# A change to a kernel

A Trainium2 kernel in raw Bass. Each change is traced through the code before it is run; then its result is given, and at the end why.

## The inputs

The reference program's inputs, by name, type and shape:

~~~text
x: float32 [8, 256, 256]
ctx_1024: float32 [8, 256, 256]
L0_xattn_Wq: float32 [256, 256]
L0_xattn_bq: float32 [256]
L0_xattn_Wk: float32 [256, 256]
L0_xattn_bk: float32 [256]
L0_xattn_Wv: float32 [256, 256]
L0_xattn_bv: float32 [256]
L0_xattn_Wo: float32 [256, 256]
L0_xattn_bo: float32 [256]
L0_ffn_router_w1: float32 [256, 128]
L0_ffn_router_w2: float32 [128, 16]
L0_ffn_w1: float32 [16, 256, 512]
L0_ffn_w2: float32 [16, 256, 512]
L0_ffn_w3: float32 [16, 512, 256]
L1_xattn_Wq: float32 [1024, 256]
L1_xattn_bq: float32 [1024]
L1_xattn_Wk: float32 [1024, 256]
L1_xattn_bk: float32 [1024]
L1_xattn_Wv: float32 [1024, 256]
L1_xattn_bv: float32 [1024]
L1_xattn_Wo: float32 [256, 1024]
L1_ffn_router_w: float32 [8, 256]
L1_ffn_w1: float32 [256, 3072]
L1_ffn_w2: float32 [3072, 256]
L2_ffn_ln_gamma: float32 [256]
L2_ffn_ln_beta: float32 [256]
L2_ffn_fc1_q: int32 [256, 1024]
L2_ffn_fc1_scales: float32 [2, 1024]
L2_ffn_fc1_bias: float32 [1024]
L2_ffn_fc2_q: int32 [1024, 256]
L2_ffn_fc2_scales: float32 [8, 256]
L2_ffn_fc2_bias: float32 [256]
L3_xattn_in_proj_weight: float32 [768, 256]
L3_xattn_in_proj_bias: float32 [768]
L3_xattn_out_proj_weight: float32 [256, 256]
L3_xattn_out_proj_bias: float32 [256]
L3_ffn_weight: float32 [256, 256]
L3_ffn_bias: float32 [256]
~~~

## The kernel

This version passes the check below. Parts that the changes do not touch are left out, as marked.

~~~python
from contextlib import ExitStack
import concourse.bass as bass
from concourse import mybir
P = 128
F32 = mybir.dt.float32
F32R = mybir.dt.float32r
I32 = mybir.dt.int32
U32 = mybir.dt.uint32
ALU = mybir.AluOpType
ACT = mybir.ActivationFunctionType
AX = mybir.AxisListType
B, S, D = 8, 256, 256
TILES = B * S // P
KC = D // P
TB = S // P
EPS = 1e-5
BANK = 512
def first(n):
    return isinstance(n, int) and n == 0
# ... lines 20 to 24 left out
def norm_stats(nc, dve, src, sem, buf, tile0, n, count, at=0):
    for j in range(n):
        last = nc.vector.bn_stats(buf.stats[:, at + j, :], src[:, tile0 + j, :])
# ... lines 28 to 31 left out
        last = nc.vector.bn_aggr(buf.mv[:, at + j, :], buf.stats[:, at + j, :])
# ... lines 33 to 35 left out
def norm_rstd(nc, pool, chip, sem, buf, n, count, at=0):
    pool.wait_ge(sem["veps"], count + 1)
    nc.gpsimd.tensor_tensor(buf.rstd[:, at:at + n], buf.veps[:, at:at + n], chip.minus_half[:, 0:n], ALU.pow).then_inc(sem["rstd"], 1)
def norm_apply(nc, dve, src, sem, buf, tile0, n, count, out, sem_out, at=0):
    dve.wait_ge(sem["rstd"], count + 1)
    for j in range(n):
        last = nc.vector.tensor_scalar(out[:, j, :], src[:, tile0 + j, :], buf.mv[:, at + j, 0:1], buf.rstd[:, at + j:at + j + 1],
                                       ALU.subtract, ALU.mult)
    last.then_inc(sem_out, 1)
def early_norms(nc):
    at = -(-nc.sbuf_base // 32) * 32
    buf, words = Bufs(), 0
# ... lines 48 to 63 left out
    buf.words = words
# ... lines 65 to 70 left out
    norm_apply(nc, dve, chip.x, sem, chip.early, g * GT, GT, g, chip.early.hn[:, g * GT:(g + 1) * GT, :], sem["hn"], g * GT)
# ... lines 72 to 85 left out
def norm_buffers(nc, ctx, stage, n):
    buf = Bufs()
    buf.stats = ctx.enter_context(nc.sbuf_tensor(f"{stage}_stats", [P, n, 6], F32))
    buf.mv = ctx.enter_context(nc.sbuf_tensor(f"{stage}_mv", [P, n, 2], F32))
    buf.veps = ctx.enter_context(nc.sbuf_tensor(f"{stage}_veps", [P, n], F32))
    buf.rstd = ctx.enter_context(nc.sbuf_tensor(f"{stage}_rstd", [P, n], F32))
    return buf
def wide_front(nc, chip, ctx, stage):
    p = Bufs()
# ... lines 95 to 101 stand in the diff
def head_attention(nc, chip, stage, w, prefetch, p):
    H, HD = 16, 64
    SCALE = HD ** -0.5
    E = H * HD
    NCH = E // P
    HPC = P // HD
    NU = NCH * TB
    NB = 2
    NPROB = 4
    NPB = 2
    LAG = 3
    CPR = BANK // S
    NKQ = NCH // CPR
    NV = TB * E // BANK
    STEP = {"hT": 6, ("k", 0): 7, ("q", 0): 8, ("k", 1): 10, ("q", 1): 11, ("v", 0): 12, ("k", 2): 13, ("v", 1): 14, ("q", 2): 15,
            ("k", 3): NU + 1, ("q", 3): NU + 2, ("v", 2): NU + LAG, ("v", 3): NU + LAG + 1}
    rounds = list(STEP)
    early = ["hT", ("q", 0)]
    FIRST_STEP = {("q", 1): 0, ("k", 2): 1, ("q", 2): 2, ("k", 3): 3, ("q", 3): 4}
# ... lines 121 to 129 stand in the diff
    def rows(h):
        return (slice(0, HD), slice(HD, P)) if h % 2 == 0 else (slice(HD, P), slice(0, HD))
    COPIES = {"k": 6, "q": 4}
    def rounds_at(s, b, more, delay=0):
# ... lines 134 to 141 stand in the diff
        def pb(name, shape):
            return ctx.enter_context(nc.psum_tensor(f"{stage}_{name}", shape, F32))
        nb = norm_buffers(nc, ctx, stage, TB)
        hn = sb("hn", [P, TB, D])
        hT_hi, hT_lo = sb("hT_hi", [P, KC, S], F32R), sb("hT_lo", [P, KC, S], F32R)
        ctxT, ctx_hi, ctx_lo = p.ctxT, p.ctx_hi, p.ctx_lo
        fresh = {what: [sb(f"{what}_fresh_{n}", [P, CPR, S], F32R) for n in ("hi", "lo")] for what in "kq"}
# ... lines 149 to 151 left out
        vb = sb("vb", [P, TB, E])
        prob = sb("prob", [P, NPROB, 2, S])
        probT = sb("probT", [P, 2, KC, 2, S])
        oT_hi = sb("oT_hi", [P, NCH, TB, P], F32R)
        oT_lo_late = sb("oT_lo", [P, NCH - w.oT_early, TB, P], F32R)
        nmax = sb("nmax", [P, NPROB, 2])
        rsum = sb("rsum", [P, NPROB, 2])
        rinv = sb("rinv", [P, NPROB, 2])
# ... lines 160 to 162 left out
        ps_p = [pb(f"proj{i}", [P, BANK]) for i in range(NPB)]
        ahead = dict(zip(p.rounds, (p.banks[i] for i in (2, 3, 4, 5, 0, 1))))
        assert nc.sbuf_base <= p.at
# ... lines 166 to 180 stand in the diff
            return ps_p[order(f).index(name) % NPB]
        def projected(f, name):
# ... lines 183 to 189 stand in the diff
            if name == "hT":
# ... lines 191 to 197 stand in the diff
        block = ctx.enter_context(nc.Block())
        @block.sync
        def _(sp):
            def context(f):
                if not first(f):
                    sp.wait_ge(sem["ctx_lo"], f)
                for kc in range(KC):
                    sp.dma_start(ctxT[:, kc, :], chip.ctxT_dram[kc * P:(kc + 1) * P, bass.ds(f * S, S)]).then_inc(sem["ctx"], 16)
# ... lines 206 to 209 left out
            def place(f, what, i, parts=("hi", "lo")):
                sp.wait_ge(sem[what + "_lo"], f * NCH + (i + 1) * CPR)
                hi, lo = fresh[what]
                for half in range(2):
                    own, other = rows(half)
                    heads = slice(2 * CPR * i + half, 2 * CPR * (i + 1), 2)
# ... lines 216 to 223 stand in the diff
                    if s == LAG + 2 and part is not None:
# ... lines 225 to 230 stand in the diff
            places(0, True)
            n = prefetch.beside(sp, sem["wload"])
            for b in range(1, B - 1):
# ... lines 234 to 240 stand in the diff
        def _(pe):
            def claim(f, name):
                r = order(f).index(name)
                if r >= NPB:
                    pe.wait_ge(*consumed(f, order(f)[r - NPB]))
                elif not first(f):
                    last_of_bank = order(f - 1)[r::NPB][-1]
                    pe.wait_ge(*consumed(f - 1, last_of_bank))
                    if r == OUT:
                        after(pe, sem["xadd"], f - 1)
                return ps_p[r % NPB]
            def front(f, name):
                if name == "hT":
                    pe.wait_ge(sem["hn"], f + 1)
                else:
                    if name == ("k", 0) or first(f) and name == ("k", 2):
                        pe.wait_ge(sem["ctx_lo"], f + 1)
                    if name == ("q", 0):
                        pe.wait_ge(sem["hT_lo"], f + 1)
                    W, W_hi, W_lo = weights[name[0]]
# ... lines 261 to 281 left out
            def scores(b, u):
# ... lines 283 to 286 left out
                after(pe, sem["prob"], b * NU + u + 1 - NB)
# ... lines 288 to 291 left out
                last.then_inc(sem["score"], 1)
            def transposes(b, u):
                pe.wait_ge(sem["probn"], b * NU + u + 1)
                after(pe, sem["probT"], b * NU + u - 1)
                for i in range(2):
                    for kc in range(KC):
                        last = nc.tensor.transpose(ps_T[u % 2][:, kc, i, :], prob[:, u % NPROB, i, kc * P:(kc + 1) * P], chip.ident[:, :])
# ... lines 299 to 305 stand in the diff
                after(pe, sem["oT_lo"], b * NCH + c - 1)
                for kc in range(KC):
                    for i in range(2):
                        at = (2 * c + i) * HD
                        last = nc.tensor.matmul(ps_o[c % 2][i * HD:(i + 1) * HD, :], vb[:, kc, at:at + HD], probT[:, c % 2, kc, i, :],
                                                start=(kc == 0), stop=(kc == KC - 1))
                last.then_inc(sem["pv"], 1)
            def output(b):
# ... lines 314 to 321 stand in the diff
                        passes = (oT_hi[:, c, qt, :], w.Wo_hi), (oT_hi[:, c, qt, :], w.Wo_lo), (oT_lo(c)[:, qt, :], w.Wo_hi)
                        for n, (o, wt) in enumerate(passes):
                            last = nc.tensor.matmul(ps_p[OUT][:, qt * D:(qt + 1) * D], o, wt[:, c, :],
                                                    start=(c == 0 and n == 0), stop=(c == NCH - 1 and n == len(passes) - 1))
                last.then_inc(sem["out"], 1)
            def batch(b, more):
                for s in range(NU):
                    scores(b, s)
                    if s >= LAG:
                        transposes(b, s - LAG)
                    elif not first(b):
                        transposes(b - 1, NU + s - LAG)
                    if s == OUT_STEP and not first(b):
                        output(b - 1)
                    if s > LAG and (s - LAG) % TB == 0:
                        weighted_values(b, (s - LAG) // TB - 1)
                    elif s <= LAG and (NU + s - LAG) % TB == 0 and not first(b):
                        weighted_values(b - 1, (NU + s - LAG) // TB - 1)
                    for name, f in rounds_at(s, b, more):
                        front(f, name)
            for name in early:
                front(0, name)
# ... lines 344 to 353 stand in the diff
                if u % TB == 0:
# ... lines 355 to 357 left out
        def _(dve):
            def context_low(f):
                dve.wait_ge(sem["ctx_hi"], f + 1)
                nc.vector.tensor_tensor(ctx_lo[:, :, :], ctxT[:, :, :], ctx_hi[:, :, :].bitcast(F32), ALU.subtract).then_inc(sem["ctx_lo"], 1)
            def hT_low(f):
                dve.wait_ge(sem["hT_hi"], f + 1)
                nc.vector.tensor_tensor(hT_lo[:, :, :], bank(f, "hT")[:, :].rearrange("p (k s) -> p k s", k=KC), hT_hi[:, :, :].bitcast(F32),
                                        ALU.subtract).then_inc(sem["hT_lo"], 1)
# ... lines 366 to 386 left out
                dve.wait_ge(sem["score"], b * NU + u + 1)
                nc.vector.tensor_reduce(nmax[:, u % NPROB, :], ps_score[u % NB][:, :, :], AX.X, ALU.max, negate=True).then_inc(sem["nmax"], 1)
            def normalise(b, u):
                dve.wait_ge(sem["prob"], b * NU + u + 1)
                nc.vector.reciprocal(rinv[:, u % NPROB, :], rsum[:, u % NPROB, :]).then_inc(sem["rinv"], 1)
                dve.wait_ge(sem["rinv"], b * NU + u + 1)
                for i in range(2):
                    last = nc.vector.tensor_scalar(prob[:, u % NPROB, i, :], prob[:, u % NPROB, i, :], rinv[:, u % NPROB, i:i + 1], None, ALU.mult)
                last.then_inc(sem["probn"], 1)
            def low_output(b, c):
                dve.wait_ge(sem["oT"], b * NCH + c + 1)
                nc.vector.scalar_tensor_tensor(oT_lo(c), ps_o[c % 2][:, :].rearrange("p (q s) -> p q s", q=TB), w.bv[:, c:c + 1], oT_hi[:, c, :, :].bitcast(F32),
                                               ALU.add, ALU.subtract).then_inc(sem["oT_lo"], 1)
# ... lines 400 to 402 left out
                nc.vector.tensor_tensor(xt, xt, ps_p[OUT][:, :].rearrange("p (j d) -> p j d", j=TB), ALU.add).then_inc(sem["xadd"], 1)
            def batch(b, more):
                for s in range(NU):
                    largest(b, s)
                    for name, f in rounds_at(s, b, more, delay=1):
                        read_round(f, name)
                    if s >= 1:
                        normalise(b, s - 1)
                    elif not first(b):
                        normalise(b - 1, NU - 1)
                    if s > LAG + 1 and (s - 1 - LAG) % TB == 0:
                        low_output(b, (s - 1 - LAG) // TB - 1)
                    elif s <= LAG + 1 and (NU + s - 1 - LAG) % TB == 0 and not first(b):
                        low_output(b - 1, (NU + s - 1 - LAG) // TB - 1)
                    if more and s == 0:
                        if first(b):
                            for back in chip.x_back[1:]:
                                dve.wait_ge(back, 16)
                        norm_stats(nc, dve, chip.x, sem, nb, (b + 1) * TB, TB, b + 1)
                    if more and s == 2:
                        norm_apply(nc, dve, chip.x, sem, nb, (b + 1) * TB, TB, b + 1, hn, sem["hn"])
                    if s == OUT_STEP + 1 and not first(b):
                        add(b - 1)
                    if not more and s == NU - 3:
                        for what in "kq":
                            dve.wait_ge(*placed(B - 1, what, NKQ - 1))
                        early_stats(nc, dve, chip, e_sem, 0)
                    if not more and s == NU - 1:
                        early_apply(nc, dve, chip, e_sem, 0)
                    if more and s == CTX_STEP:
                        context_low(b + 1)
            dve.wait_ge(chip.x_back[0], 16)
            norm_stats(nc, dve, chip.x, sem, nb, 0, TB, 0)
            read_round(0, ("k", 0))
# ... lines 437 to 446 stand in the diff
                    low_output(B - 1, (s - 1 - LAG) // TB - 1)
                if s == NU + 1:
# ... lines 449 to 455 left out
        def _(act):
# ... lines 457 to 463 stand in the diff
                nc.scalar.copy(hT_hi[:, :, :], bank(f, "hT")[:, :].rearrange("p (k s) -> p k s", k=KC)).then_inc(sem["hT_hi"], 1)
            def high_part(what, f, c):
                act.wait_ge(*projected(f, (what, c // CPR)))
                ps, o = bank(f, (what, c // CPR)), c % CPR
                if o == 0:
                    if c > 0:
                        act.wait_ge(*placed(f, what, c // CPR - 1))
# ... lines 471 to 481 left out
                act.wait_ge(sem["nmax"], b * NU + u + 1)
# ... lines 483 to 485 left out
                last.then_inc(sem["prob"], 1)
            def keep_probT(b, u):
                c, hh, qt = unit(u)
                act.wait_ge(sem["T"], b * NU + u + 1)
                if qt == 0:
                    after(act, sem["pv"], b * NCH + c - 1)
                nc.scalar.copy(probT[:, c % 2, :, :, qt * P:(qt + 1) * P], ps_T[u % 2][:, :, :, :]).then_inc(sem["probT"], 1)
            def keep_output(b, c):
                act.wait_ge(sem["pv"], b * NCH + c + 1)
                nc.scalar.activation(oT_hi[:, c, :, :], ps_o[c % 2][:, :].rearrange("p (q s) -> p q s", q=TB), ACT.Identity,
                                     bias=w.bv[:, c:c + 1]).then_inc(sem["oT"], 1)
            def batch(b, more):
                for s in range(NU):
                    for name, f in rounds_at(s, b, more, delay=1):
                        read_round(f, name)
                    if s >= LAG:
                        keep_probT(b, s - LAG)
                    elif not first(b):
                        keep_probT(b - 1, NU + s - LAG)
                    exponentials(b, s)
                    if s > LAG and (s - LAG) % TB == 0:
                        keep_output(b, (s - LAG) // TB - 1)
                    elif s <= LAG and (NU + s - LAG) % TB == 0 and not first(b):
                        keep_output(b - 1, (NU + s - LAG) // TB - 1)
                    if more and s == CTX_STEP:
                        context_high(b + 1)
# ... lines 512 to 516 left out
            def place_first_queries():
                act.wait_ge(sem["q_hi"], CPR)
                for half in range(2):
                    own, other = rows(half)
                    act.dma_start(q2[own, slice(half, 2 * CPR, 2), :].bitcast(F32),
                                  fresh["q"][0][own, :, :].bitcast(F32)).then_inc(placed(0, "q", 0)[0], 16)
            def keep_first_v(i):
                act.wait_ge(*projected(0, ("v", i)))
                half, j = divmod(i, TB)
# ... lines 526 to 530 left out
            for i in range(1, NV):
                keep_first_v(i)
            read_round(0, ("q", 0))
# ... lines 534 to 543 stand in the diff
                if u % TB == 0:
                    keep_output(B - 1, u // TB - 1)
        @block.gpsimd
        def _(pool):
            chip.sems.clear_last_stage(nc)
            norm_rstd(nc, pool, chip, sem, nb, TB, 0)
            norm_rstd(nc, pool, chip, sem, nb, TB, 1)
# ... lines 551 to 557 stand in the diff
def narrow_head_attention(nc, chip, stage, w, prefetch, late=(), x_rest=(), linear=None, out=None, start=(), ready=None):
    H, HD = 16, 16
    SCALE = HD ** -0.5
    E = H * HD
    NCH = E // P
    NPAIR = H // 2
    NT = B * NPAIR
    PPU = 4
# ... lines 566 to 570 left out
    RING = 4
    NPT = 4
    NO = 4
    NV = 3
    NPROJ = 3
    LAG = 7
    HALF = 64
    K1, K2 = 3 * HD, 3 * HD + 2
    STRIP = 2 * HD
# ... lines 580 to 595 left out
    BLOCK, TOP, TINY = 32, 7.5, 1e-30
# ... lines 597 to 620 left out
        def sb(name, shape, dt=F32):
            return ctx.enter_context(nc.sbuf_tensor(f"{stage}_{name}", shape, dt))
# ... lines 623 to 630 left out
            hn = sb("hn", [P, TB, D])
            hT_hi, hT_lo = sb("hT_hi", [P, KC, S], F32R), sb("hT_lo", [P, KC, S], F32R)
            ctxT = sb("ctxT", [P, KC, S])
            ctx_hi, ctx_lo = sb("ctx_hi", [P, KC, S], F32R), sb("ctx_lo", [P, KC, S], F32R)
# ... lines 635 to 639 left out
        vb = sb("vb", [P, NV, TB, H, STRIP])
        probT = sb("probT", [P, NPT, 2, KC, S])
        osb = sb("osb", [P, NO, S])
        on = sb("on", [P, 2, TB, P])
        oT = sb("oT", [P, NCH, TB, P])
        nmax = sb("nmax", [P, 2, TB, 2 * PPU])
        m_hi, m_lo = (sb(n, [2 * PPU, 2, S], F32R) for n in ("m_hi", "m_lo"))
        rinv = sb("rinv", [P, 2, 2 * TB * PPU])
# ... lines 648 to 662 left out
        sem = {**stage_semaphores(nc, chip, stage, " ".join(name for name in names.split() if name not in made)), **made}
        l_sem = {name: sem["l_" + name] for name in "stats aggr veps rstd hn".split()} if linear else None
        e_sem = {name: sem["e_" + name] for name in "stats aggr veps rstd hn".split()} if start else None
        projected = {"hT": "hTp", "q": "qp", "k": "kp", "v": "vp", "mT": "mTp", "OT": "OTp", "BT": "BTp", "out": "outp", "XT": "XTp", "lin": "linp"}
        consumed = {"hT": "hT_lo", "q": "q_lo", "k": "k_lo", "v": "vb", "mT": "m_lo", "OT": "on", "BT": "oT", "out": "xadd", "XT": "kept", "lin": "l_xadd"}
# ... lines 668 to 678 left out
                after(sp, sem["ctx_lo"], f)
                for kc in range(KC):
                    sp.dma_start(ctxT[:, kc, :], chip.ctxT_dram[kc * P:(kc + 1) * P, f * S:(f + 1) * S]).then_inc(sem["ctx"], 16)
# ... lines 682 to 729 left out
                    pe.wait_ge(sem["hn"], n + 1)
# ... lines 731 to 736 left out
                        pe.wait_ge(sem["W_lo"], "kqv".index(kind) + 1)
# ... lines 738 to 741 left out
                        pe.wait_ge(sem["ctx_lo"], n + 1)
# ... lines 743 to 751 left out
                    pe.wait_ge(sem["nmax"], 2 * PPU * (n + 1))
# ... lines 753 to 761 left out
                    pe.wait_ge(sem["on"], n + 1)
# ... lines 763 to 776 left out
                        pe.wait_ge(sem["late"], 16 * len(late))
                    pe.wait_ge(sem["oT"], NCH * (n + 1))
# ... lines 779 to 791 left out
                        pe.wait_ge(sem["nmax"], 2 * (T - 1) + i + 1)
# ... lines 793 to 810 left out
                    last_s.then_inc(sem["score"], 1)
# ... lines 812 to 816 left out
                    pe.wait_ge(sem["vb"], f + 1)
# ... lines 818 to 823 left out
                last.then_inc(sem["pv"], 1)
# ... lines 825 to 836 left out
                dve.wait_ge(sem["W_hi"], "kqv".index(kind) + 1)
                if kind == "q":
                    nc.vector.tensor_scalar(w.bq, w.bq, SCALE, None, ALU.mult).then_inc(sem["bq"], 1)
                    nc.vector.scalar_tensor_tensor(lo, W, SCALE, hi[:, :, :].bitcast(F32), ALU.mult, ALU.subtract).then_inc(sem["W_lo"], 1)
                else:
                    nc.vector.tensor_tensor(lo, W, hi[:, :, :].bitcast(F32), ALU.subtract).then_inc(sem["W_lo"], 1)
            def hT_low(f):
                dve.wait_ge(sem["hT_hi"], f + 1)
                nc.vector.tensor_tensor(hT_lo[:, :, :], bank("hT", f)[:, :].rearrange("p (k s) -> p k s", k=KC),
                                        hT_hi[:, :, :].bitcast(F32), ALU.subtract).then_inc(sem["hT_lo"], 1)
# ... lines 847 to 1172 left out
def expert_choice_ffn(nc, chip, stage, w, prefetch, heads, p):
    E, CAP, FF = 16, 64, 512
    RH = 128
    NF = FF // P
    SLOTS = B * CAP // P
    SN = SLOTS * P
# ... lines 1179 to 1181 left out
    with ExitStack() as ctx:
        def sb(name, shape, dt=F32):
            return ctx.enter_context(nc.sbuf_tensor(f"{stage}_{name}", shape, dt))
# ... lines 1185 to 1191 left out
        prob = sb("prob", [P, S])
        nmax = sb("nmax", [P, 1])
        rsum = sb("rsum", [P, 1])
        rinv = sb("rinv", [P, 1])
# ... lines 1196 to 1204 left out
        rows = hn[:, 0:2 * SLOTS, :].rearrange("p (q s) d -> p q s d", q=2)
        z = hn[:, 2 * SLOTS:4 * SLOTS, :].rearrange("p (q s) d -> p q s d", q=2)
        rowsT_hi, rowsT_lo = (sb(f"rowsT_{n}", [P, KC, SN], F32R) for n in ("hi", "lo"))
        gate = sb("gate", [P, 2, SN])
        y = sb("y", [P, 2, SN])
        y_hi = sb("y_hi", [P, NF, SN], F32R)
# ... lines 1211 to 1232 stand in the diff
                sp.dma_start(chip.h_rows.rearrange("(t p) d -> p t d", p=P)[:, g * GT:(g + 1) * GT, :],
                             hn[:, g * GT:(g + 1) * GT, :]).then_inc(sem["saved"], 16)
            sp.dma_start(chip.x_rows.rearrange("(t p) d -> p t d", p=P), chip.x[:, :, :]).then_inc(sem["x_saved"], 16)
            def load(e):
# ... lines 1237 to 1242 stand in the diff
            for kc in range(KC):
                sp.dma_start(p.ctxT[:, kc, :], chip.ctxT_dram[kc * P:(kc + 1) * P, 0:S]).then_inc(p.sem["ctx"], 16)
            sp.wait_ge(sem["saved"], 16 * GROUPS)
            sp.wait_ge(sem["added"], GATHERS * (E - 1))
# ... lines 1247 to 1250 left out
        def _(pe):
# ... lines 1252 to 1324 left out
                    logits(g - 2)
# ... lines 1326 to 1333 stand in the diff
                pair_of(i, True)
            pair_of(E // 2 - 1, False)
# ... lines 1336 to 1342 stand in the diff
                    for n, (c, W, kc) in enumerate(passes):
                        last = nc.tensor.matmul(ps[:, :], c[:, kc, j * P:(j + 1) * P], W[:, kc, half * BANK:(half + 1) * BANK],
                                                start=(n == 0), stop=(n == len(passes) - 1))
                else:
                    passes = [(W, c, kc) for W, c in ((W_hi, p.ctx_hi), (W_hi, p.ctx_lo), (W_lo, p.ctx_hi)) for kc in range(KC)]
# ... lines 1348 to 1357 left out
        def _(dve):
# ... lines 1359 to 1392 left out
            def low_weights(e, q, n):
                dve.wait_ge(sem["W_hi"], 3 * e + n + 1)
                nc.vector.tensor_tensor(matrix(W_lo[q], n), matrix(w.raw, n), matrix(W_hi[q], n).bitcast(F32), ALU.subtract).then_inc(sem["W_lo"], 1)
# ... lines 1396 to 1427 left out
            def heads_low(n):
                what, kc = HEAD_PIECES[n]
                W, W_hi, W_lo = (m[:, kc, :] for m in heads[what])
                dve.wait_ge(sem["heads_hi"], n + 1)
                if what == "q":
                    nc.vector.scalar_tensor_tensor(W_lo, W, heads["scale"], W_hi.bitcast(F32), ALU.mult, ALU.subtract).then_inc(sem["heads_lo"], 1)
                else:
                    nc.vector.tensor_tensor(W_lo, W, W_hi.bitcast(F32), ALU.subtract).then_inc(sem["heads_lo"], 1)
            def pair_of(i, more):
                for q in range(2):
# ... lines 1438 to 1442 left out
                    if more:
                        dve.wait_ge(sem["rows_due"], 3 + 2 * e)
                        nc.vector.tensor_copy(next_token[:, q, :], token[:, :, bass.ds(e + 2, 1)].rearrange("p s e -> p (s e)"))
                    if last_expert:
                        context_low()
# ... lines 1448 to 1461 stand in the diff
            pair_of(0, True)
            with dve.Fori(1, E // 2 - 1) as i:
# ... lines 1464 to 1466 left out
        def _(act):
# ... lines 1468 to 1497 left out
                high(e, NF - 1)
# ... lines 1499 to 1505 stand in the diff
            def context_high():
                act.wait_ge(p.sem["ctx"], 16 * KC)
                nc.scalar.copy(p.ctx_hi[:, :, :], p.ctxT[:, :, :]).then_inc(p.sem["ctx_hi"], 1)
# ... lines 1509 to 1525 left out
                high_weights(0, 0, g - 1)
# ... lines 1527 to 1532 stand in the diff
                pair_of(i, True)
            pair_of(E // 2 - 1, False)
        @block.gpsimd
        def _(pool):
# ... lines 1537 to 1549 left out
            def pair_of(i, more):
                for q in range(2):
# ... lines 1552 to 1559 left out
                    pool.wait_ge(sem["rows_due"], done)
                    if more:
                        gather(q)
                    after(pool, sem["added"], GATHERS * e)
# ... lines 1564 to 1571 stand in the diff
            rows_of(scatter_row, 0).then_inc(sem["rows_due"], 1)
            pool.wait_ge(sem["rows_due"], 3)
            pool.wait_ge(sem["saved"], 16 * GROUPS)
            gather(0)
            gather(1)
            pool.wait_ge(sem["x_saved"], 16)
# ... lines 1578 to 1581 left out
        def sb(name, shape, dt=F32):
            return ctx.enter_context(nc.sbuf_tensor(f"{stage}_{name}", shape, dt))
# ... lines 1584 to 1794 left out
GT = 4
GN = GT * P
GROUPS = TILES // GT
def quantised_front(nc, chip, ctx, stage, w):
    q = Bufs()
    F = 1024
    NF = F // P
    def sb(name, shape, dt=F32):
        return ctx.enter_context(nc.sbuf_tensor(f"{stage}_{name}", shape, dt))
# ... lines 1804 to 1830 left out
    def low_weights(dve, n):
        dve.wait_ge(sem["W_hi"], n + 1)
        nc.vector.tensor_tensor(q.W_lo[n][:, :, :], q.W[n][:, :, :], q.W_hi[n][:, :, :].bitcast(F32), ALU.subtract).then_inc(sem["W_lo"], 1)
# ... lines 1834 to 1860 left out
def narrow_front(nc, chip, stage, w, even, even_parts, odd_parts):
    p = Bufs()
    E, NCH, RING, PPU, HD, HALF = D, D // P, 4, 4, 16, 64
# ... lines 1864 to 1985 left out
        def sb(name, shape, dt=F32):
            return ctx.enter_context(nc.sbuf_tensor(f"{stage}_{name}", shape, dt))
# ... lines 1988 to 2166 left out
        def sb(name, shape, dt=F32):
            return ctx.enter_context(nc.sbuf_tensor(f"{stage}_{name}", shape, dt))
# ... lines 2169 to 2348 left out
            def low_weights(n):
                dve.wait_ge(sem["W_hi"], n + 1)
                raw, hi, lo = piece(n)
                nc.vector.tensor_tensor(lo, raw, hi.bitcast(F32), ALU.subtract).then_inc(sem["W_lo"], 1)
# ... lines 2353 to 2554 left out
def load_heads(a, prefix, E, at, parts, high=None):
# ... lines 2556 to 2566 left out
    narrow = E == D
# ... lines 2568 to 2571 left out
    if not narrow:
# ... lines 2573 to 2576 left out
        w.oT_lo = [bare[:, i:i + D].rearrange("p (q s) -> p q s", q=TB) for i in (*range(0, E, D), E + 32)]
        w.oT_early = len(w.oT_lo)
    rows = lambda name: a[prefix + name].rearrange("(k p) e -> p k e", p=P)
# ... lines 2580 to 2587 stand in the diff
            sp.dma_start(dst, src).then_inc(sem, 16)
        sp.wait_ge(sem, 16 * len(dmas))
    return w, fetch
def load_quantised(a, at, parts):
# ... lines 2592 to 2599 left out
    def fetch(sp, sem, dmas):
        for dst, src in dmas:
            sp.dma_start(dst, src).then_inc(sem, 16)
        return len(dmas)
# ... lines 2604 to 2609 left out
def load_choice(a, at, parts):
    w = Weights()
    FF = 512
    words = 3 * KC * FF
    w.raw = at[:, 0:words]
    w.low = [parts[:, (1 + q) * words:(2 + q) * words] for q in range(2)]
    w.high = parts[:, 3 * words:4 * words]
# ... lines 2617 to 2628 stand in the diff
    NF = a["L1_W1"].shape[1] // P
    w.W1_hi = high[:, 0:KC * NF * P].rearrange("p (k f) -> p k f", k=KC)
# ... lines 2631 to 2636 left out
    def fetch(sp, sem, dmas):
        for dst, src in dmas:
            sp.dma_start(dst, src).then_inc(sem, 16)
        return len(dmas)
# ... lines 2641 to 2655 left out
    def fetch(sp, sem):
        sp.dma_start(w.W, a["L3_W"].rearrange("(o p) d -> p o d", p=P)).then_inc(sem, 16)
        sp.dma_start(w.bias, a["L3_bias"].partition_broadcast(P)).then_inc(sem, 16)
        return 2
    return w, fetch
def build(nc, a, out):
    with ExitStack() as ctx:
        def sb(name, shape, dt=F32):
            return ctx.enter_context(nc.sbuf_tensor(name, shape, dt))
# ... lines 2665 to 2674 left out
        chip.pair_rows = nc.dram_tensor("pair_rows", (2 * B * S + P, D), F32).ap()
        chip.y_rows = nc.dram_tensor("y_rows", (2 * B * S + (2 * TILES + 7) * P, D), F32).ap()
# ... lines 2677 to 2694 left out
        def fetch_pairs(queue, f):
            for i in range(2):
                half = chip.y_rows[i * B * S:(i + 1) * B * S, :].rearrange("(t p) d -> p t d", p=P)
                queue.dma_start(chip.pair_out[:, i, f * TB:(f + 1) * TB, :], half[:, f * TB:(f + 1) * TB, :]).then_inc(chip.y_back[f], 16)
        chip.fetch_pairs = fetch_pairs
        w1, fetch1 = load_choice(a, area_odd, odd_parts)
# ... lines 2701 to 2703 left out
        w0, fetch0 = load_heads(a, "L0_", 256, area_even, even_parts)
        w2, fetch2 = load_heads(a, "L1_", 1024, area_even, even_parts, odd_parts)
        w6, fetch6 = load_heads(a, "L3_", 256, area_even, even_parts)
        chip.stage_base = nc.sbuf_base
        x_tiles = a["x"].rearrange("(t p) d -> p t d", p=P)
# ... lines 2709 to 2720 stand in the diff
                  lambda: quantised_ffn(nc, chip, "f5", w5, fetch6, front5(), front6()),
                  lambda: narrow_head_attention(nc, chip, "a6", w6, fetch7, linear=w7, out=out, ready=front6())]
        ahead = []
        behind, between = [], ExitStack()
        def front2():
            if not behind:
                behind.append(wide_front(nc, chip, between, "a2f"))
            return behind[0]
# ... lines 2729 to 2798 left out
~~~

## The check

Each version is built for the chip and then run in the instruction-level simulator with its race detector on. The run must end, and the outputs must be finite and agree with the reference within bounds. A version can fail by a data race, a semaphore race, a deadlock, NaN or inf, wrong values, a read of memory that it has not written, or a refusal by the build. The simulator fills memory that was never written with NaN and refuses most reads of bytes that still belong to an earlier tile.

## Change 1, to the kernel above

~~~diff
--- before.py
+++ after.py
@@ -95,7 +95,9 @@
     p.at = (nc.sbuf_usable_end - 3 * 4 * KC * S) // 32 * 32
     p.ctxT, p.ctx_hi, p.ctx_lo = (nc.alloc_sbuf_tensor_at(f"{stage}_{name}", [P, KC, S], dt, offset=p.at + 4 * KC * S * i)
                                   for i, (name, dt) in enumerate((("ctxT", F32), ("ctx_hi", F32R), ("ctx_lo", F32R))))
-    p.sem = {name: nc.alloc_semaphore(name=f"{stage}_{name}") for name in "ctx ctx_hi ctx_lo ahead".split()}
+    p.sem = {name: nc.alloc_semaphore(name=f"{stage}_{name}") for name in "ctx ctx_hi ctx_lo ahead v_stored".split()}
+    p.staged = range(1, 5)
+    p.v_dram = nc.dram_tensor(f"{stage}_values", (len(p.staged) * P, TB * 4 * D), F32).ap()
     p.rounds = [("k", 0), ("v", 0), ("v", 1), ("k", 1), ("v", 2), ("v", 3)]
     p.banks = [ctx.enter_context(nc.psum_tensor(f"{stage}_bank{i}", [P, BANK], F32)) for i in range(6)]
     return p
@@ -121,9 +123,12 @@
     first_rounds = early + list(FIRST_STEP)
     OUT_STEP = LAG + 2
     CTX_STEP = LAG + 3
+    VALUES_STEP = LAG + NCH + 1
     OUT = len(rounds) % NPB
-    PER = [len(rounds[k::NPB]) for k in range(NPB)]
-    FEWER = [len(rounds[k::NPB]) - len(first_rounds[k::NPB]) for k in range(NPB)]
+    without_v = [name for name in rounds if name[0] != "v"]
+    SPLIT_V = [f for f in range(B) if f not in p.staged]
+    def order(f):
+        return first_rounds if f == 0 else without_v if f in p.staged else rounds
     def unit(u):
         c, qt = divmod(u, TB)
         return c, (2 * c, 2 * c + 1), qt
@@ -134,8 +139,8 @@
         if first(b):
             own = [name for name in first_rounds if name in FIRST_STEP and FIRST_STEP[name] + delay == s]
         else:
-            own = [name for name in rounds if STEP[name] + delay == NU + s]
-        return [(name, b) for name in own] + [(name, b + 1) for name in rounds if more and STEP[name] + delay == s]
+            own = [name for name in order(b) if STEP[name] + delay == NU + s]
+        return [(name, b) for name in own] + [(name, b + 1) for name in (order(b + 1) if more else ()) if STEP[name] + delay == s]
     with ExitStack() as ctx:
         def sb(name, shape, dt=F32):
             return ctx.enter_context(nc.sbuf_tensor(f"{stage}_{name}", shape, dt))
@@ -166,15 +171,13 @@
         sb("first_context", [P, (nc.sbuf_usable_end - nc.sbuf_base) // 4 - 8])
         sem = stage_semaphores(nc, chip, stage,
                    "stats aggr veps rstd hn zeros proj0 proj1 out hT_hi hT_lo k_hi k_lo "
-                   "q_hi q_lo vb score nmax prob rinv probn T probT pv oT oT_lo Wo_hi Wo_lo xadd wload x x_rest "
+                   "q_hi q_lo vb v_back score nmax prob rinv probn T probT pv oT oT_lo Wo_hi Wo_lo xadd wload x x_rest "
                    "k_placed0 k_placed1 k_placed2 k_placed3 q_placed0 q_placed1 q_placed2 q_placed3 e_stats e_aggr e_veps e_rstd e_hn")
         chip.sems.this_stage += p.sem.values()
         sem.update(p.sem)
         e_sem = {name: sem["e_" + name] for name in "stats aggr veps rstd hn".split()}
         weights = {"k": (w.WkT, w.Wk_hi, w.Wk_lo), "q": (w.WqT, w.Wq_hi, w.Wq_lo), "v": (w.WvT, w.Wv_hi, w.Wv_lo)}
         proj = (sem["proj0"], sem["proj1"])
-        def order(f):
-            return first_rounds if first(f) else rounds
         def bank(f, name):
             if first(f) and name in ahead:
                 return ahead[name]
@@ -183,7 +186,7 @@
             if first(f) and name in ahead:
                 return sem["ahead"], p.rounds.index(name) + 1
             r = order(f).index(name)
-            return proj[r % NPB], f * PER[r % NPB] + r // NPB + 1 - (0 if first(f) else FEWER[r % NPB])
+            return proj[r % NPB], sum(len(order(g)[r % NPB::NPB]) for g in range(f)) + r // NPB + 1
         def placed(f, what, i):
             return sem[f"{what}_placed{i}"], 16 * COPIES[what] * (f + 1)
         def consumed(f, name):
@@ -191,7 +194,7 @@
                 return sem["hT_lo"], f + 1
             what, i = name
             if what == "v":
-                return sem["vb"], f * NV + i + 1
+                return sem["vb"], SPLIT_V.index(f) * NV + i + 1
             return sem[what + "_lo"], f * NCH + (i + 1) * CPR
         def oT_lo(c):
             return w.oT_lo[c] if c < w.oT_early else oT_lo_late[:, c - w.oT_early, :, :]
@@ -216,8 +219,17 @@
                     copies = [(k_hi, own, hi), (k_hi, other, hi), (k_lo, own, lo)] if what == "k" else [(q2, own, hi), (q2, other, lo)]
                     for to, at, part in copies if len(parts) == 2 else copies[1:]:
                         sp.dma_start(to[at, heads, :].bitcast(F32), part[own, :, :].bitcast(F32)).then_inc(placed(f, what, i)[0], 16)
+            def fetch_values(f, half):
+                sp.wait_ge(sem["pv"], (f - 1) * NCH + (half + 1) * NCH // 2)
+                values = p.v_dram[p.staged.index(f) * P:(p.staged.index(f) + 1) * P, :].rearrange("p (j e) -> p j e", j=TB)
+                at = slice(half * BANK, (half + 1) * BANK)
+                sp.dma_start(vb[:, :, at], values[:, :, at]).then_inc(sem["v_back"], 16)
             def places(b, more, part=None):
                 for s in range(NU):
+                    if s == VALUES_STEP and b + 1 in p.staged:
+                        fetch_values(b + 1, 0)
+                    if s == LAG + 1 and b in p.staged:
+                        fetch_values(b, 1)
                     for name, f in rounds_at(s, b, more, delay=1):
                         if name != "hT" and name[0] != "v":
                             place(f, *name)
@@ -225,6 +237,7 @@
                         prefetch.part(sp, sem["wload"], part)
                     if s == CTX_STEP and b + 2 < B:
                         context(b + 2)
+            sp.wait_ge(p.sem["v_stored"], 16 * NV * len(p.staged))
             place(0, "k", 0)
             place(0, "q", 0, parts=("lo",))
             place(0, "k", 1)
@@ -234,7 +247,7 @@
                 places(b, True, b - 1 if b - 1 < prefetch.early_parts else None)
             n += prefetch.early_parts
             places(B - 1, False)
-            sp.wait_ge(sem["vb"], B * NV)
+            sp.wait_ge(sem["vb"], len(SPLIT_V) * NV)
             n += prefetch.behind(sp, sem["wload"])
             sp.wait_ge(sem["wload"], 16 * n)
         @block.tensor
@@ -299,7 +312,11 @@
                 last.then_inc(sem["T"], 1)
             def weighted_values(b, c):
                 if c % (NCH // 2) == 0:
-                    pe.wait_ge(sem["vb"], b * NV + (1 if c == 0 else 2) * TB)
+                    halves = 1 if c == 0 else 2
+                    if b in p.staged:
+                        pe.wait_ge(sem["v_back"], 16 * (2 * p.staged.index(b) + halves))
+                    else:
+                        pe.wait_ge(sem["vb"], SPLIT_V.index(b) * NV + halves * TB)
                 if first(b) and c == 1:
                     pe.wait_ge(*consumed(0, ("k", 1)))
                 pe.wait_ge(sem["probT"], b * NU + TB * (c + 1))
@@ -314,8 +331,8 @@
                 pe.wait_ge(sem["oT_lo"], (b + 1) * NCH)
                 if first(b):
                     pe.wait_ge(sem["Wo_lo"], 1)
-                held = rounds[OUT::NPB][-1]
-                pe.wait_ge(*consumed(b + 1 if not isinstance(b, int) or b < B - 1 else b, held))
+                of = min(b + 1, B - 1)
+                pe.wait_ge(*consumed(of, order(of)[OUT::NPB][-1]))
                 after(pe, sem["xadd"], b)
                 for qt in range(TB):
                     for c in range(NCH):
@@ -344,10 +361,8 @@
             pe.wait_ge(sem["zeros"], 2)
             pe.wait_ge(sem["vb"], NV)
             pe.wait_ge(*consumed(0, ("k", 0)))
-            batch(0, True)
-            with pe.Fori(1, B - 1) as b:
-                batch(b, True)
-            batch(B - 1, False)
+            for b in range(B):
+                batch(b, b + 1 < B)
             for u in range(NU - LAG, NU + 1):
                 if u < NU:
                     transposes(B - 1, u)
@@ -437,10 +452,8 @@
             norm_apply(nc, dve, chip.x, sem, nb, 0, TB, 0, hn, sem["hn"])
             for name in [*early, ("k", 1)]:
                 read_round(0, name)
-            batch(0, True)
-            with dve.Fori(1, B - 1) as b:
-                batch(b, True)
-            batch(B - 1, False)
+            for b in range(B):
+                batch(b, b + 1 < B)
             normalise(B - 1, NU - 1)
             for s in range(NU, NU + LAG + 2):
                 if (s - 1 - LAG) % TB == 0:
@@ -457,7 +470,7 @@
             def context_high(f):
                 act.wait_ge(sem["ctx"], 16 * KC * (f + 1))
                 if not first(f):
-                    act.wait_ge(*projected(f - 1, ("v", NV - 1)))
+                    act.wait_ge(*projected(f - 1, ("v", NV - 1) if f > 1 and f - 1 not in p.staged else ("k", NKQ - 1)))
                 nc.scalar.copy(ctx_hi[:, :, :], ctxT[:, :, :]).then_inc(sem["ctx_hi"], 1)
             def hT_high(f):
                 act.wait_ge(*projected(f, "hT"))
@@ -534,10 +547,8 @@
             place_first_queries()
             zeros(1)
             read_round(0, ("k", 1))
-            batch(0, True)
-            with act.Fori(1, B - 1) as b:
-                batch(b, True)
-            batch(B - 1, False)
+            for b in range(B):
+                batch(b, b + 1 < B)
             for u in range(NU - LAG, NU + 1):
                 if u < NU:
                     keep_probT(B - 1, u)
@@ -551,7 +562,7 @@
             nc.gpsimd.tensor_copy(w.Wo_hi, w.WoT).then_inc(sem["Wo_hi"], 1)
             pool.wait_ge(sem["Wo_hi"], 1)
             nc.gpsimd.tensor_tensor(w.Wo_lo, w.WoT, w.Wo_hi.bitcast(F32), ALU.subtract).then_inc(sem["Wo_lo"], 1)
-            with pool.Fori(2, B) as f:
+            for f in range(2, B):
                 norm_rstd(nc, pool, chip, sem, nb, TB, f)
             for g in range(chip.early_groups):
                 early_rstd(nc, pool, chip, e_sem, g)
@@ -1211,22 +1222,33 @@
         y_lo = sb("y_lo", [P, NF, SN], F32R)
         W_hi = [w.high, sb("W_hi", [P, 3 * KC * FF], F32R)[:, :]]
         W_lo = w.low
+        Wv_hi = sb("Wv_hi", [P, KC, 4 * D], F32R)
+        split = lambda words: words.rearrange("p (k s) -> p k s", k=KC)
+        raw_context = [split(area[:, 0:2, :].rearrange("p i s -> p (i s)")[:, h * KC * S:(h + 1) * KC * S]) for area in (gate, y) for h in range(2)]
+        context_hi, context_lo = ([split(area[:, n, :]) for n in range(NF)] for area in (y_hi, y_lo))
+        V_SLOTS, V_BANKS, V_BEFORE = 8, 4, 10
+        values = [(f, half, t) for f in p.staged for half in range(2) for t in range(TB)]
+        staging = hT[:, :, :].rearrange("p k t -> p (k t)")
         ps_T, ps_gate, ps_value = p.banks[0:2], p.banks[2:4], p.banks[4:6]
         ps_z = [pb(f"z{i}", [P, 2, D]) for i in range(2)]
         ps_hidden, ps_logit, ps_slot = ps_gate[0], ps_z[0], ps_T[0]
         sem = stage_semaphores(nc, chip, stage,
                    "stats aggr veps rstd hn hTp hT hidden routerT logit top next nmax exp slotp slot "
-                   "saved x_saved heads_hi heads_lo rows_due gathered0 gathered1 rowsTp rowsT up gate y y_hi y_lo rowsT_lo W_hi W_lo down weighted added wload raw")
+                   "saved x_saved v_context v_hi v_context_hi v_lo v_context_lo v_ready v_kept heads_hi heads_lo rows_due gathered0 gathered1 rowsTp rowsT up gate y y_hi y_lo rowsT_lo W_hi W_lo down weighted added wload raw")
         gathered = (sem["gathered0"], sem["gathered1"])
         def matrix(words, n):
             return words[:, n * KC * FF:(n + 1) * KC * FF].rearrange("p (k f) -> p k f", k=(KC, KC, NF)[n])
         def three(a_hi, a_lo, b_hi, b_lo):
             return (a_hi, b_hi), (a_hi, b_lo), (a_lo, b_hi)
         ahead = [p.banks[i] for i in (2, 3, 4, 5, 0, 1)]
-        HEAD_PIECES = [(what, kc) for what in "kvq" for kc in range(KC)]
+        HEAD_PIECES = [(what, kc) for what in "kqv" for kc in range(KC)]
         block = ctx.enter_context(nc.Block(no_gpsimd_drain=True))
+        v_banks = [ps_value[0], ps_value[1], ps_gate[1], ps_z[1][:, :, :].rearrange("p i d -> p (i d)")]
         @block.sync
         def _(sp):
+            for n, f in enumerate(p.staged):
+                for kc in range(KC):
+                    sp.dma_start(raw_context[n][:, kc, :], chip.ctxT_dram[kc * P:(kc + 1) * P, f * S:(f + 1) * S]).then_inc(sem["v_context"], 16)
             for g in range(GROUPS):
                 if g >= E_G:
                     sp.wait_ge(sem["hn"], g - E_G + 1)
@@ -1237,6 +1259,12 @@
                 sp.wait_ge(sem["W_lo"], 3 * e)
                 sp.dma_start(w.raw, chip.experts_dram[bass.ds(e * P, P), :]).then_inc(sem["raw"], 16)
             load(1)
+            for n, (f, half, t) in enumerate(values):
+                sp.wait_ge(sem["v_kept"], n + 1)
+                rows_of_batch = slice(p.staged.index(f) * P, (p.staged.index(f) + 1) * P)
+                at = t * 4 * D + half * BANK
+                slot = n % V_SLOTS
+                sp.dma_start(p.v_dram[rows_of_batch, at:at + BANK], staging[:, slot * BANK:(slot + 1) * BANK]).then_inc(p.sem["v_stored"], 16)
             prefetch(sp, sem["wload"])
             with sp.Fori(2, E) as e:
                 load(e)
@@ -1326,8 +1354,28 @@
             hidden(GROUPS - 1)
             logits(GROUPS - 2)
             logits(GROUPS - 1)
+            def value_round(n):
+                f, half, t = values[n]
+                h = p.staged.index(f)
+                if n == 0:
+                    pe.wait_ge(sem["v_lo"], KC)
+                pe.wait_ge(sem["v_context_lo"], h + 1)
+                if n >= V_BANKS:
+                    pe.wait_ge(sem["v_kept"], n - V_BANKS + 1)
+                _, _, Wv_lo = heads["v"]
+                hi, lo = context_hi[h], context_lo[h]
+                passes = [(c, W, kc) for c, W in ((hi, Wv_hi), (hi, Wv_lo), (lo, Wv_hi)) for kc in range(KC)]
+                for i, (c, W, kc) in enumerate(passes):
+                    last = nc.tensor.matmul(v_banks[n % V_BANKS][:, :], c[:, kc, t * P:(t + 1) * P], W[:, kc, half * BANK:(half + 1) * BANK],
+                                            start=(i == 0), stop=(i == len(passes) - 1))
+                last.then_inc(sem["v_ready"], 1)
+            for n in range(V_BEFORE):
+                value_round(n)
             transpose_slots()
+            for n in range(V_BEFORE, len(values)):
+                value_round(n)
             pe.wait_ge(sem["slot"], 4)
+            pe.wait_ge(sem["v_kept"], len(values))
             transpose_rows(0, 0, 0)
             pair_of(0, True)
             with pe.Fori(1, E // 2 - 1) as i:
@@ -1336,7 +1384,10 @@
             def round_ahead(name, ps):
                 what, i = name
                 W, W_hi, W_lo = heads[what]
-                pe.wait_ge(sem["heads_lo"], KC * (1 + "kv".index(what)))
+                if what == "k":
+                    pe.wait_ge(sem["heads_lo"], KC)
+                else:
+                    W_hi = Wv_hi
                 if what == "v":
                     half, j = divmod(i, TB)
                     passes = [(c, W, kc) for c, W in ((p.ctx_hi, W_hi), (p.ctx_hi, W_lo), (p.ctx_lo, W_hi)) for kc in range(KC)]
@@ -1448,14 +1499,20 @@
                         heads_low(3)
                     weigh(e, q, last_expert)
                 if not more:
-                    heads_low(4)
-                    heads_low(5)
                     nc.vector.tensor_scalar(heads["bq"], heads["bq"], heads["scale"], None, ALU.mult).then_inc(sem["heads_lo"], 1)
-                    dve.wait_ge(sem["heads_lo"], len(HEAD_PIECES) + 1)
+                    dve.wait_ge(sem["heads_lo"], 2 * KC + 1)
             for g in range(E_G, GROUPS):
                 norm_stats(nc, dve, chip.x, sem, nb, g * GT, GT, g - E_G, g * GT)
                 norm_apply(nc, dve, chip.x, sem, nb, g * GT, GT, g - E_G, hn[:, g * GT:(g + 1) * GT, :], sem["hn"], g * GT)
-            for n in range(3):
+            _, _, Wv_lo = heads["v"]
+            for kc in range(KC):
+                dve.wait_ge(sem["v_hi"], kc + 1)
+                nc.vector.tensor_tensor(Wv_lo[:, kc, :], heads["v"][0][:, kc, :], Wv_hi[:, kc, :].bitcast(F32), ALU.subtract).then_inc(sem["v_lo"], 1)
+            low_weights(0, 0, 0)
+            for n in range(len(p.staged)):
+                dve.wait_ge(sem["v_context_hi"], n + 1)
+                nc.vector.tensor_tensor(context_lo[n], raw_context[n], context_hi[n].bitcast(F32), ALU.subtract).then_inc(sem["v_context_lo"], 1)
+            for n in range(1, 3):
                 low_weights(0, 0, n)
             choose()
             low_rows(0)
@@ -1499,7 +1556,9 @@
             def heads_high(n):
                 what, kc = HEAD_PIECES[n]
                 W, W_hi, W_lo = (m[:, kc, :] for m in heads[what])
-                if what == "q":
+                if what == "v":
+                    nc.scalar.copy(W_hi, Wv_hi[:, kc, :].bitcast(F32)).then_inc(sem["heads_hi"], 1)
+                elif what == "q":
                     nc.scalar.activation(W_hi, W, ACT.Copy, scale=heads["scale"]).then_inc(sem["heads_hi"], 1)
                 else:
                     nc.scalar.copy(W_hi, W).then_inc(sem["heads_hi"], 1)
@@ -1527,6 +1586,12 @@
             keep_hidden(GROUPS - 1)
             act.wait_ge(sem["nmax"], 1)
             nc.scalar.activation(prob[:, :], ps_logit[:, 0, :], ACT.Exp, bias=nmax[:, :], accum_out=rsum[:, :]).then_inc(sem["exp"], 1)
+            for n in range(len(values)):
+                act.wait_ge(sem["v_ready"], n + 1)
+                if n >= V_SLOTS:
+                    act.wait_ge(p.sem["v_stored"], 16 * (n - V_SLOTS + 1))
+                slot = n % V_SLOTS
+                nc.scalar.copy(staging[:, slot * BANK:(slot + 1) * BANK], v_banks[n % V_BANKS][:, :]).then_inc(sem["v_kept"], 1)
             keep_rows(0)
             pair_of(0, True)
             with act.Fori(1, E // 2 - 1) as i:
@@ -1564,8 +1629,14 @@
                     if more or q == 0:
                         rows_of(scatter_row, 1 - q).then_inc(sem["rows_due"], 1)
                     scatter(q, not more and q == 1)
+            for kc in range(KC):
+                nc.gpsimd.tensor_copy(Wv_hi[:, kc, :], heads["v"][0][:, kc, :]).then_inc(sem["v_hi"], 1)
             for g in range(E_G, GROUPS):
                 norm_rstd(nc, pool, chip, sem, nb, GT, g - E_G, g * GT)
+            pool.wait_ge(sem["v_context"], 16 * KC * len(p.staged))
+            pool.wait_ge(sem["hn"], GROUPS - E_G)
+            for n in range(len(p.staged)):
+                nc.gpsimd.tensor_copy(context_hi[n], raw_context[n]).then_inc(sem["v_context_hi"], 1)
             pool.wait_ge(sem["next"], 1)
             rows_of(gather_row, 0).then_inc(sem["rows_due"], 1)
             rows_of(gather_row, 1).then_inc(sem["rows_due"], 1)
@@ -2580,8 +2651,9 @@
     w.late = [(w.WoT, rows("WoT")), (w.bv, a[prefix + "bv"])]
     if w.bo is not None:
         w.late.append((w.bo, a[prefix + "bo"].partition_broadcast(P)))
+    w.values = (w.WvT, rows("WvT"))
     def fetch(sp, sem, late=True):
-        dmas = [(w.WqT, rows("WqT")), (w.WkT, rows("WkT")), (w.WvT, rows("WvT")), (w.bq, a[prefix + "bq"]), (w.bk, a[prefix + "bk"])]
+        dmas = [(w.WqT, rows("WqT")), (w.WkT, rows("WkT")), *([w.values] if narrow else []), (w.bq, a[prefix + "bq"]), (w.bk, a[prefix + "bk"])]
         if late:
             dmas += w.late
         for dst, src in dmas:
@@ -2617,12 +2689,12 @@
     at = at[:, 4 * words:]
     w.router1 = at[:, 0:KC * P].rearrange("p (k f) -> p k f", k=KC)
     w.router2, w.first_row = at[:, KC * P:KC * P + 240], at[:, KC * P + 240:KC * P + 244].bitcast(U32)
-    def fetch(sp, sem):
+    def fetch(sp, sem, also=()):
         dmas = [(w.router1, a["L0_router1"].rearrange("(k p) f -> p k f", p=P)), (w.router2, a["L0_router2"]), (w.first_row, a["first_row"])]
         dmas.append((w.raw, a["L0_experts"][0:P, :]))
-        for dst, src in dmas:
+        for dst, src in [*dmas, *also]:
             sp.dma_start(dst, src).then_inc(sem, 16)
-        return len(dmas)
+        return len(dmas) + len(also)
     return w, fetch
 def load_top2(a, at, parts, high):
     w = Weights()
@@ -2709,12 +2781,12 @@
         rows = lambda name: a["L0_" + name].rearrange("(k p) e -> p k e", p=P)
         start = [("k_raw", w0.WkT, rows("WkT")), ("k_raw", w0.bk, a["L0_bk"]), ("x_first", chip.x[:, 0:TB, :], x_tiles[:, 0:TB, :]),
                  ("q_raw", w0.WqT, rows("WqT")), ("ident", chip.ident[:, :], a["ident"]), ("q_raw", w0.bq, a["L0_bq"]), ("v_raw", w0.WvT, rows("WvT"))]
-        stages = [lambda: narrow_head_attention(nc, chip, "a0", w0, fetch1, w0.late, [(chip.x[:, TB:2 * TB, :], x_tiles[:, TB:2 * TB, :]),
+        stages = [lambda: narrow_head_attention(nc, chip, "a0", w0, lambda sp, sem: fetch1(sp, sem, [w2.values]), w0.late, [(chip.x[:, TB:2 * TB, :], x_tiles[:, TB:2 * TB, :]),
                                                                                                (chip.x[:, 2 * TB:, :], x_tiles[:, 2 * TB:, :])],
                                                 start=start),
                   lambda: expert_choice_ffn(nc, chip, "f1", w1, fetch2, {"k": (w2.WkT, w2.Wk_hi, w2.Wk_lo), "q": (w2.WqT, w2.Wq_hi, w2.Wq_lo),
                                                                          "v": (w2.WvT, w2.Wv_hi, w2.Wv_lo), "bq": w2.bq, "scale": 64 ** -0.5,
-                                                                         "loads": 16 * (5 + len(w2.late))}, front2()),
+                                                                         "loads": 16 * (4 + len(w2.late))}, front2()),
                   lambda: (head_attention(nc, chip, "a2", w2, fetch3, front2()), between.close()),
                   lambda: top2_experts(nc, chip, "f3", w3, fetch3),
                   lambda: context_attention(nc, chip, "a4", prefetch5, w5, front5()),
~~~

### Trace

1. Hunks in diff order.
   - wide_front: adds semaphore v_stored, p.staged = 1..4, and DRAM p.v_dram with 512 rows of 2048 words.
   - head_attention tables: VALUES_STEP, without_v, SPLIT_V, order(f); rounds_at and projected recount; consumed for v uses SPLIT_V.
   - head_attention sync: fetch_values, new semaphore v_back, wait on v_stored; final vb wait is len(SPLIT_V) * NV.
   - head_attention tensor: weighted_values waits on v_back or vb; output picks its held round by order. All engine loops are unrolled; context_high has a new wait; the pool loop is unrolled.
   - expert_choice_ffn buffers: Wv_hi, raw_context over gate and y, context_hi/lo over y_hi/y_lo, staging over hT, four v_banks; seven new semaphores.
   - expert_choice_ffn engines: SP context loads and 16 stores; PE value_round; DVE Wv_lo and context_lo; ACT staging copies; pool Wv_hi and context_hi; HEAD_PIECES order becomes k, q, v.
   - Loading: w2.WvT is fetched by fetch1 during a0; "loads" drops from 5 to 4 plus late.

2. Shapes. SLOTS = 8*64/128 = 4 and SN = 512. gate and y are [P,2,512], 1024 words, so two contexts of KC*S = 512 words each fit: four raw contexts. y_hi has NF = 4 rows of 512, one per context. values has 4*2*2 = 16 entries. Offsets in v_dram are t*1024 + half*512, up to 1536 + 512 = 2048, the row size. In bounds.

3. Round counts. rounds has 13 names, without_v 9 (hT,k0,q0,k1,q1,k2,q2,k3,q3), first_rounds 7. OUT = 1. Bank 0 takes 4 rounds in batch 0, then 5 in a staged batch; bank 1 takes 3, then 4. projected(1,("k",0)) = proj1 at 3 + 0 + 1 = 4. projected(5,"hT") = proj0 at 4 + 4*5 + 1 = 25. Consistent with order(f), assuming the unprinted increment in front uses the same index.

4. Does output still find its bank free? output(0) at step 5 of batch 1 waits consumed(1, k3), k3 being projected at step 1. output(4) at step 5 of batch 5 waits on ("v",2) of 5, projected at step 3. Last, output(7) uses of = 7. claim for the next k0 at step 7 waits on the last of the bank and on xadd. No cycle.

5. vb counts. SPLIT_V = [0,5,6,7]; batch 5, v0 is 1*4 + 1 = 5, following batch 0's four. The final wait is 16. Good. context_high(2) waits on k3 of batch 1, the last context reader there; context_high(6) waits on v3 of 5; context_high(1) waits on k3 of 0, whose v rounds ran in f1. Closed.

6. Heads bookkeeping. heads_low runs for 0..3, four increments, plus bq makes 5 = 2*KC + 1. fetch2 issues Wq, Wk, bq, bk and late: 4 + len(late), matching "loads". Wv_hi is written by pool, split by DVE after v_hi, and read by PE after v_lo = KC. The physical places of w2.WvT and w2.Wv_lo lie in left-out lines; nothing printed shows a conflict.

7. f1 blocking. ACT copies values 0..7, then at n = 8 waits for v_stored 16. SP first passes load(1), which needs W_lo 3; DVE gives it after low_weights 1 and 2. PE does rounds 0..9, then transpose_slots, which needs choose, which needs exp; ACT issues exp before its copies. PE round 9 needs v_kept 6. No circle. PE waits v_kept = 16 before transpose_rows(0,0,0), so the four banks are free by then.

8. Who orders staging reuse? SP runs `sp.wait_ge(sem["v_kept"], n + 1)` then `sp.dma_start(...).then_inc(p.sem["v_stored"], 16)`. ACT runs `if n >= V_SLOTS: act.wait_ge(p.sem["v_stored"], 16 * (n - V_SLOTS + 1))`. For n = 8 the slot is 0, and the wait is v_stored >= 16, meant as "store 0 has landed". By then ACT has copied 0..7, so v_kept can be 8, and SP may have issued stores 0..7 with no completion wait between them. Eight DMAs on one semaphore can be in flight.

9. Can 16 come from other stores? The Trainium skill's DMA page says that each DMA's increment is made of separate completions of up to 16 engines, that completion is not FIFO per issuing engine, and that with two DMAs in flight on one semaphore a wait for the earlier one can pass on the later one's increments. So 16 may be reached with part of store 0 outstanding, and ACT then overwrites slot 0 under its read. n = 9 (32), middle n = 12 (80) and n = 15 (128) have the same shape. Does another line close it? The PE's v_kept waits count ACT copies, not stores, and v_ready counts matmuls. Nothing waits on the earlier store alone. The total wait in a2, 16*4*4 = 256, is sound only for the total.

10. v_back. fetch_values(1,0) runs at step 12 of batch 0 after pv >= 4; fetch_values(1,1) at step 4 of batch 1 after pv >= 8. PE waits v_back >= 16 at weighted_values(1,0), step 5 of batch 1. pv = 8 comes from batch 0's c = 7 and needs no v_back. So the second fetch can be in flight when PE waits for 16: can its increments meet it? The middle case, batch 3, waits 80 while the fetch for 96 may be open. Between batches it is ordered: pv of (f-1, c=3) follows PE's wait for half 0 only, and pv of c = 4 onward follows half 1. Within a batch the doubt stands.

11. Contrast with nearby counts. ctx is waited at 16*KC*(f+1), with the next batch's loads gated; the placed semaphores are split per index; x_back and y_back are per piece; v_context is waited at its total. None of these waits on a partial count over open DMAs, so `v_stored` differs.

12. vb WAR: fetch_values waits on pv for the half last read. Staging against hT readers: value_round follows hidden on PE, whose matmuls complete in program order, and ACT waits v_ready. Both closed.

13. Forecast: counts, shapes and blocking hold up. The fault met first is the v_stored wait in f1, a partial wait that increments of several open stores can meet. The resulting overwrite would be the data side of the same thing, but the wait itself is what fails to be ordered. A semaphore race is expected, unless DMAs of one queue are taken as completing in order.

Verdict before the run: it fails with a semaphore race (chance of passing: 17 in 100).

### Result

The version failed with a semaphore race.

~~~text
SemaphoreRace: Activation (I-5411) waits for semaphore $191 a2f_v_stored >= 16, which can be met by SP (I-3730) (incremented it to 16) and also by SP (I-3744) (incremented it to 128): on hardware the wait may pass after either.
~~~

## Trying a fix

Steps 8 and 9 found it: SP I-3730 is store 0 (16), I-3744 store 7 (128), both open under Activation's wait for 16. SP must finish each store first. Step 10's `v_back` gets the same; `pv` of c = 3 precedes the half-1 wait.

~~~diff
--- before.py
+++ after.py
@@ -225,4 +225,5 @@
                 at = slice(half * BANK, (half + 1) * BANK)
                 sp.dma_start(vb[:, :, at], values[:, :, at]).then_inc(sem["v_back"], 16)
+                sp.wait_ge(sem["v_back"], 16 * (2 * p.staged.index(f) + half + 1))
             def places(b, more, part=None):
                 for s in range(NU):
@@ -1266,4 +1267,5 @@
                 slot = n % V_SLOTS
                 sp.dma_start(p.v_dram[rows_of_batch, at:at + BANK], staging[:, slot * BANK:(slot + 1) * BANK]).then_inc(p.sem["v_stored"], 16)
+                sp.wait_ge(p.sem["v_stored"], 16 * (n + 1))
             prefetch(sp, sem["wload"])
             with sp.Fori(2, E) as e:
~~~

Each later store or fetch is now issued after SP has seen the full count of the earlier one, so its increments follow those that Activation or PE counts. The last store is also finished before SP leaves f1. The new waits are on DMAs already issued, so they add no circle, and no semaphore is added. The remaining risk is a data race or wrong value behind left-out lines, such as the placement of `w2.WvT`. Chance of passing: 66 in 100.

The patched version passed the check.

The pass confirms the `v_stored` repair. The patched version was not run on a chip. The patch cures the fault but adds more order than needed: "SP must finish each store first" is too strong, since a semaphore per slot would do. It gives up the overlap between stores, and the wait in `fetch_values` holds SP's placements behind each fetch.

## Why change 1 failed

By the Trainium skill's DMA page, completion is not FIFO per issuing engine, so a later DMA's increments can fill an earlier one's count. Such an increment is safe only if ordered after the wait or after the counted increments. Before the change neither ring nor store existed: the values of batches 1 to 4 were projected in a2. On a chip ACT could overwrite a slot still being read; that harm was not run.

The trace in hindsight. The forecast was right. Steps 8 and 9 decided it. The message names only the wait for 16; the thresholds 32, 80 and 128 follow from the printed lines.

Step 10's reason for "Between batches it is ordered" does not carry it. `fetch_values(2, 0)` waits for pv >= 12, which is c = 3 of batch 1. The PE's wait for v_back 32 comes only at c = 4, so that wait does not order the fetches for 32 and 48.

Step 10's main doubt, v_back 16 met by the second fetch, leaves out the placements: SP issues `place(1, "q", 1)` behind the first fetch, and ACT waits for it before the `q_lo` that `place(1, "q", 2)` needs ahead of the second fetch. No message named v_back, so no run shows that the checker would have objected to it.

Step 7 rests on left-out `choose` and `transpose_slots`, step 3 on the increment in `front`, step 6 on weight placement.

To carry over. When DMAs share one completion semaphore, as the stores of a ring or the fetches of two halves do, look at each partial wait for a DMA that it does not count. If that DMA is ordered neither after the wait nor after the counted increments, the count does not show that the counted DMAs have finished.
